# Residual chain of normalised convolutions, quantised convolution, box filter, Hilbert mixing

A Trainium2 kernel in raw Bass, and a series of changes to it. Each change is traced through the code, then its result is given.

The kernel collects operations in one `Queue` per engine and plays each queue on its engine at the end. An operation may increment a named semaphore through `do`, and the token it returns becomes a `wait_ge` where a later operation lists it, unless that queue has already waited for as much; `step` chains operations one after another, and `barrier` makes every queue wait for all counts. The work runs in phases that pass whole images through DRAM: a shifted convolution into `x1`, a quantised convolution into `x2`, a box filter of width 17 into `x3`, then the Hilbert and mixing stage. Inside the quantised-convolution and box-filter phases, `load` fills a ring of `xin` buffers some tiles ahead while the scalar, vector, pool and tensor engines work on earlier windows. A buffer is refilled behind two waits, one on the stores counted in its `sd` semaphore and one on the last statistics instruction of the tile it held.

## The inputs

The reference program's inputs, by name, type and shape:

~~~text
x: float32 [4, 16, 512, 512]
L0_conv_blk1_w1: float32 [1, 3, 5, 5]
L0_conv_blk1_b1: float32 [1]
L0_conv_blk1_w2: float32 [1, 3, 5, 5]
L0_conv_blk1_b2: float32 [1]
L0_conv_blk1_w3: float32 [1, 3, 5, 5]
L0_conv_blk1_b3: float32 [1]
L0_conv_blk1_a: float32 []
L0_conv_blk1_b: float32 []
L0_conv_blk1_c: float32 []
L0_conv_blk2_w1: float32 [1, 3, 5, 5]
L0_conv_blk2_b1: float32 [1]
L0_conv_blk2_w2: float32 [1, 3, 5, 5]
L0_conv_blk2_b2: float32 [1]
L0_conv_blk2_w3: float32 [1, 3, 5, 5]
L0_conv_blk2_b3: float32 [1]
L0_conv_blk2_a: float32 []
L0_conv_blk2_b: float32 []
L0_conv_blk2_c: float32 []
L1_conv_weight_int8: float32 [16, 16, 3, 3]
L1_conv_scale_weight: float32 [16]
L1_conv_bias: float32 [16]
L3_conv_w_real: float32 [16, 16, 3, 3]
L3_conv_w_imag: float32 [16, 16, 3, 3]
L3_conv_b_real: float32 [16]
L3_conv_b_imag: float32 [16]
~~~

## The kernel

This version passes the check below. Parts that the changes do not touch are left out, as marked.

~~~python
from contextlib import ExitStack
import numpy as np
import concourse.bass as bass
from concourse import mybir
F32 = mybir.dt.float32
F16 = mybir.dt.float16
ALU = mybir.AluOpType
ACT = mybir.ActivationFunctionType
AX = mybir.AxisListType
NB, NC, NH, NW = 4, 16, 512, 512
PAD = 8
PW = NW + 2 * PAD
RW = 2 * PW
DX = [-8, -4, -2, -1, 0, 1, 2, 4, 8]
GS = 32.0
YS = 1024.0
WS = 1024.0
NPIX = 2 * NH * NW
MAGIC = 12582912.0
def split16(a):
    hi = a.astype(np.float16)
    return hi, (a - hi.astype(np.float64)).astype(np.float16)
def constants():
    c = {}
    def refl(v):
        return -v if v < 0 else (2 * (NH - 1) - v if v >= NH else v)
# ... lines 27 to 100 left out
    def __init__(self, sem):
        self.sem, self.n = sem, 0
    def add(self, inc):
        self.n += inc
        return (self, self.n)
class Queue:
    def __init__(self):
        self.ops, self.seen = [], {}
    def wait(self, *tokens):
        for t in tokens:
            if t is None:
                continue
            count, value = t
            if self.seen.get(id(count), 0) < value:
                self.seen[id(count)] = value
                self.ops.append(lambda e, s=count.sem, v=value: e.wait_ge(s, v))
    def do(self, fn, count=None, inc=1, waits=()):
        self.wait(*waits)
        if count is None:
            self.ops.append(fn)
            return None
        self.ops.append(lambda e: fn(e).then_inc(count.sem, inc))
        return count.add(inc)
    def play(self, eng):
        for op in self.ops:
            op(eng)
def build(nc, a, k, out):
    x = a["x"]
    xs = nc.dram_tensor("xs", (NB, NC // 2, NH, 2, RW), F16).ap()
    ys = nc.dram_tensor("ys", (NB, NC // 2, NH, 2, RW), F16).ap()
    x1 = nc.dram_tensor("x1", (NB, NH, NC, NW), F32).ap()
    x2 = nc.dram_tensor("x2", (NB, NH, NC, NW), F32).ap()
    x3 = nc.dram_tensor("x3", (NB, NH, NC, NW), F32).ap()
    mom = nc.dram_tensor("mom", (NB, 4, 3, NC, NW), F32).ap()
    def dram(t, off, ap):
        return bass.AP(tensor=t.tensor, offset=t.offset + off, ap=ap)
    top = ExitStack()
    with top:
        counts = []
        def count(name):
            counts.append(Count(top.enter_context(nc.semaphore(name))))
            return counts[-1]
# ... lines 143 to 146 left out
        def step(name, fn):
            last[0] = queues[name].do(fn, ch[name], 16 if name == "sp" else 1, [last[0]])
            return last[0]
        def barrier():
            tokens = [(c, c.n) for c in counts if c.n]
            for q in queues.values():
                q.wait(*tokens)
            last[0] = None
        def phase(fn):
            with ExitStack() as ctx:
                fn(ctx)
        def sb(ctx, name, shape, dt):
            return ctx.enter_context(nc.sbuf_tensor(name, shape, dt))
        def ps(ctx, name, shape, dt=F32):
            return ctx.enter_context(nc.psum_tensor(name, shape, dt))
# ... lines 162 to 194 left out
        def inverse(tot, c2, col):
            step("dve", lambda e: e.tensor_scalar(c2[:, 1:2], tot, 1e-30, None, ALU.max))
            step("act", lambda e: e.activation(c2[:, 2:3], c2[:, 1:2], ACT.Sqrt))
            step("dve", lambda e: e.reciprocal(c2[:, 3:4], c2[:, 2:3]))
            step("dve", lambda e: e.tensor_scalar(col[:, 0:1], c2[:, 3:4], WS, None, ALU.mult))
            step("dve", lambda e: e.reciprocal(col[:, 1:2], col[:, 0:1]))
        def weights0(ctx):
# ... lines 202 to 222 left out
            yield
            dve.wait(loaded)
            pe.wait(loaded)
            for blk in range(2):
                for d, runs in enumerate([[(2, 0, 5)], [(1, 0, 2), (4, 2, 1), (6, 3, 2)], [(0, 0, 2), (4, 2, 1), (7, 3, 2)]]):
# ... lines 228 to 246 left out
            for blk in range(2):
# ... lines 248 to 251 left out
                step("dve", lambda e, blk=blk: e.tensor_reduce(cbias[:, blk:blk + 1], c2[:, 4:7], AX.X, ALU.add))
                dve.wait(t3)
                for var in range(3):
                    step("dve", lambda e, var=var, blk=blk: e.tensor_scalar(
# ... lines 256 to 260 left out
        def weights13(ctx, psum):
# ... lines 262 to 286 left out
            def tt(o, i0, i1, op):
                return step("dve", lambda e: e.tensor_tensor(o, i0, i1, op))
            def ts(o, i0, s, op=ALU.mult, s2=None, op2=None):
                if op2 is None:
                    return step("dve", lambda e: e.tensor_scalar(o, i0, s, s2, op))
                return step("dve", lambda e: e.tensor_scalar(o, i0, s, s2, op, op2))
            def six(u_r, u_i, outs):
                ts(outs[0], u_r[:, :, 1], 1.0)
                ts(outs[1], u_i[:, :, 1], -1.0)
                tt(outs[2], u_r[:, :, 0], u_r[:, :, 2], ALU.add)
                tt(outs[3], u_i[:, :, 0], u_i[:, :, 2], ALU.add)
                ts(outs[3], outs[3], -1.0)
                tt(outs[4], u_i[:, :, 0], u_i[:, :, 2], ALU.subtract)
                tt(outs[5], u_r[:, :, 0], u_r[:, :, 2], ALU.subtract)
            def part0():
                pe.wait(loaded)
                step("pe", lambda e: e.matmul(p1[:, 0:432], rep[:, :], w16[:, :, :].rearrange("p j n -> p (j n)"), start=True, stop=True))
            def part1():
                dve.wait(loaded)
                step("dve", lambda e: e.tensor_copy(rp[:, :, :].rearrange("p j n -> p (j n)"), p1[:, 0:432]))
                step("dve", lambda e: e.memset(qf[:, :, :], 0.0))
# ... lines 308 to 329 left out
            def part2():
                step("pe", lambda e: e.matmul(p1[:, 0:1], ones[:, :], c2[:, 0:1], start=True, stop=True))
# ... lines 332 to 354 left out
            def apart(fn):
                def run():
                    other, last[0] = last[0], chain[0]
                    pe.wait(other)
                    fn()
                    chain[0], last[0] = last[0], other
                return run
            yield [apart(fn) for fn in (part0, part1, part2, part3)]
        def norm_input(ctx):
# ... lines 364 to 373 left out
            d = f_t[0][:, 0:1]
            def load(i):
                b, g = divmod(i, 8)
                src = x[b, 2 * g:2 * g + 2].rearrange("c (p r) w -> p c (r w)", r=4)
                tok[i] = sp.do(lambda e: e.dma_start(xin[i % 2][:, :, :], src), ld[i % 2], 16, [lo_t.get(i - 2)])
            def views(i):
                xr = xin[i % 2][:, :, :].rearrange("p c (r w) -> p c r w", w=NW)
                return xr, [h[:, :, l, PAD:PAD + NW].rearrange("p (r c) w -> p c r w", c=2) for l in range(2)]
            def v0(i):
                for j in range(8):
                    t = dve.do(lambda e, j=j: e.bn_stats(st[:, j, :], xin[i % 2][:, j // 4, 512 * (j % 4):512 * (j % 4) + 512]), a_bn, 1, [tok[i]])
                last[0] = t
                step("dve", lambda e: e.bn_aggr(m[:, 0, :], st[:, :, :].rearrange("p a b -> p (a b)")))
            def p0(i):
                step("pe", lambda e: e.matmul(p1[:, 0:1], ones[:, :], m[:, :, 0], start=True, stop=True))
            def v1(i):
                step("dve", lambda e: e.tensor_scalar(mm[:, 0:1], p1[:, 0:1], 1.0 / 128, None, ALU.mult))
                step("dve", lambda e: e.tensor_tensor(d, m[:, :, 0], mm[:, 0:1], ALU.subtract))
                step("dve", lambda e: e.scalar_tensor_tensor(d, d, d, m[:, :, 1], ALU.mult, ALU.add))
            def p1_(i):
                step("pe", lambda e: e.matmul(p1[:, 1:2], ones[:, :], d, start=True, stop=True))
            def v2(i):
                step("dve", lambda e: e.tensor_scalar(f_t[1][:, 0:1], p1[:, 1:2], 1.0 / 128, None, ALU.mult))
                root(f_t[1][:, 0:1], rstd[:, 0:1], 1, eps5)
                t = step("dve", lambda e: e.tensor_scalar(mm[:, 1:2], rstd[:, 0:1], GS, None, ALU.mult))
                xv = xin[i % 2][:, :, :].rearrange("p c n -> p (c n)")
                g_t[i] = dve.do(lambda e: e.tensor_scalar(xv, xv, mm[:, 0:1], mm[:, 1:2], ALU.subtract, ALU.mult), a_g, 1, [t])
                last[0] = g_t[i]
            def s2(i):
                xr, (hi, lo) = views(i)
                hi_t[i] = act.do(lambda e: e.activation(hi, xr, ACT.Copy), a_hi, 1, [g_t[i], (sd, sd.n) if sd.n else None])
            def v3(i):
                xr, (hi, lo) = views(i)
                lo_t[i] = dve.do(lambda e: e.tensor_tensor(lo, xr, hi, ALU.subtract), a_lo, 1, [hi_t[i]])
            def s3(i):
                hv = h[:, :, :, :].rearrange("p r l w -> p (r l) w")
                pool.do(lambda e: e.tensor_copy(hv[:, :, 0:PAD], hv[:, :, 2 * PAD:PAD:-1]), a_pad, 1, [lo_t[i]])
                t = pool.do(lambda e: e.tensor_copy(hv[:, :, PAD + NW:PW], hv[:, :, PW - PAD - 2:PW - 2 * PAD - 2:-1]), a_pad, 1)
                b, g = divmod(i, 8)
                dst = xs[b, g].rearrange("(p r) c w -> p (r c w)", r=4)
                xs_t[i] = sp.do(lambda e: e.dma_start(dst, h[:, :, :, :].rearrange("p r l w -> p (r l w)")), sd, 16, [t])
# ... lines 415 to 418 left out
        with ExitStack() as ctx:
# ... lines 420 to 422 left out
            NU = NB * 16
# ... lines 424 to 436 left out
                def more():
                    other, last[0] = last[0], cell[0]
                    t = next(w0, None)
                    cell[0], last[0] = last[0], other
                    return t
# ... lines 442 to 463 left out
            def place(u):
                blk, r = divmod(u, NU)
                b, pq = divmod(r, 16)
                return blk, b, pq // 2, pq % 2
            def load(u):
                blk, b, p, half = place(u)
                src = ys if blk else xs
                buf, c = win[u % 3], ld[u % 3]
                near = range(max(0, p - 1), min(8, p + 2))
                waits = [pe_t.get(u - 3)]
                if blk:
                    waits += [ys_t[16 * b + 2 * g + q] for g in near for q in range(2)]
                else:
                    waits += [xs_t[8 * b + g] for g in near]
                if u < 3:
                    waits += [sel_free if u == 0 else drained]
                for j in range(4):
                    chn = 2 * p - 1 + j
                    chn = 1 if chn < 0 else (NC - 2 if chn >= NC else chn)
                    base = src[b, chn // 2, :, chn % 2, :]
                    one = (0, 0) if half == 0 else (NH - 32, 15)
                    r0, k0 = (8, 1) if half == 0 else (16 * 16 - 8, 0)
                    dst = buf[32 * j:32 * j + 32, :, :]
                    sp.do(lambda e, dst=dst, base=base, r0=r0, k0=k0: e.dma_start(
                        dst[:, k0:k0 + 15, :], dram(base, 2 * r0 * RW, [[2 * RW, 32], [32 * RW, 15], [1, RW]])), c, 16, waits)
                    tok[u] = sp.do(lambda e, dst=dst, base=base, one=one: e.dma_start(
                        dst[:, one[1], :], dram(base, 2 * one[0] * RW, [[2 * RW, 32], [1, RW]])), c, 16)
            def rows(t, u, j, m, row, chan):
                blk, b, p, half = place(u)
                return dram(t, b * NC * NH * NW + (2 * p + m) * chan + (256 * half + 16 * j) * row,
                            [[row, 16], [64 * row, 4], [1, NW]])
            def xwin(u):
                return xa[u % 2][:, 0, :].rearrange("p (g w) -> p g w", w=NW)
            def load_res(u):
                s = sd[1][u % 2]
                waits = [mm_t.get(u - 2), (s, s.n) if s.n else lo_t[8 * NB - 2 + u % 2]]
                for j, m in ((j, m) for j in range(4) for m in range(2)):
                    xtok[u] = sp.do(lambda e, j=j, m=m: e.dma_start(
                        xwin(u)[32 * j + m:32 * j + 32:2, :, :], rows(x, u, j, m, NW, NH * NW)), xd[u % 2], 16, waits)
            def products(u, g):
                blk, b, p, half = place(u)
                n = 4 * u + g
                pg, buf = pp[:, n % 4, :], win[u % 3]
                pe.wait(tok[u], ev_t.get(n - 4))
                for di, dx in enumerate(DX):
                    for z, (wl, xl) in enumerate(((0, 0), (0, 1), (1, 0))):
# ... lines 510 to 524 left out
            def halves(u, g):
                n, s = 4 * u + g, sd[0][u % 2]
                y, tl = yt[u % 2], tt_[n % 3]
                hi, lo = y[:, g, 0, PAD:PAD + NW], y[:, g, 1, PAD:PAD + NW]
                th = dve.do(lambda e: e.tensor_scalar(hi, tl[:, :], YS, None, ALU.mult), c_hi, 1,
                            [ev_t[n], (s, s.n) if u >= 2 and g == 0 else None])
                out_t[n] = dve.do(lambda e: e.scalar_tensor_tensor(lo, tl[:, :], YS, hi, ALU.mult, ALU.subtract), c_lo, 1, [th])
# ... lines 532 to 541 left out
            def total(u, g):
                blk, b, p, half = place(u)
                n, xw, tl = 4 * u + g, xwin(u), tt_[(4 * u + g) % 3]
                out_t[n] = dve.do(lambda e: e.tensor_tensor(xw[:, g, :], tl[:, :], xw[:, g, :], ALU.add), c_lo, 1, [ev_t[n], xtok[u]])
                return dve.do(lambda e: e.bn_stats(st[:, 4 * half + g, :], xw[:, g, :]), c_hi, 1, [out_t[n], agg[0]])
            def send_x1(u, t):
                blk, b, p, half = place(u)
                r, xw = u - NU, xwin(u)
                flat = xw.rearrange("p g w -> p (g w)")
                dve.do(lambda e: e.tensor_reduce(x1max[:, r:r + 1], flat, AX.X, ALU.max), c_hi, 1, [t])
                mm_t[u] = dve.do(lambda e: e.tensor_reduce(x1min[:, r:r + 1], flat, AX.X, ALU.min), c_hi, 1, [t])
                if half == 1:
                    agg[0] = dve.do(lambda e: e.bn_aggr(mv1[:, r // 2, :], st[:, :, :].rearrange("p a b -> p (a b)")), c_hi, 1, [t])
                for j, m in ((j, m) for j in range(4) for m in range(2)):
                    sp.do(lambda e, j=j, m=m: e.dma_start(
                        rows(x1, u, j, m, NC * NW, NW), xw[32 * j + m:32 * j + 32:2, :, :]), sd[1][u % 2], 16,
                        [out_t[4 * u + 3]])
            load(0)
            load(1)
            pe.wait(drained)
            act.wait(drained)
            for u in range(2 * NU):
                blk, b, p, half = place(u)
                nxt = (u + 1) // 2 + 2
                if blk and u + 2 < 2 * NU:
                    load(u + 2)
                for g in range(4):
                    between = ()
                    if nxt < 8 * NB and g // 2 == half:
                        between = stages[(g + 2) % 4]
                        between[0](nxt)
# ... lines 573 to 590 left out
                if not blk:
                    load(u + 2)
                if half == 0 and nxt + 2 < 8 * NB:
                    load_x(nxt + 2)
            barrier()
# ... lines 596 to 598 left out
        hil = sb(top, "f_hil", [128, 2, 2, 2, 260], F16)
        phi = sb(top, "f_phi", [128, 64, 128], F16)
        id16 = sb(top, "f_id", [128, 128], F16)
        bmov = sb(top, "f_bm", [2, 512], F32)
        fc = count("f_const")
        fc_t = sp.do(lambda e: e.dma_start(chs[:, :, :], k["chs"]), fc, 16)
        fc_t = sp.do(lambda e: e.dma_start(cs[:, :, :, :], dram(k["cs"], 0, [[0, 128], [1, 1024]])), fc, 16)
        fc_t = sp.do(lambda e: e.dma_start(hil[:, :, :, :, :], k["hil"]), fc, 16)
        fc_t = sp.do(lambda e: e.dma_start(phi[:, :, :], k["phi"]), fc, 16)
        fc_t = sp.do(lambda e: e.dma_start(id16[:, :], k["id16"]), fc, 16)
        fc_t = sp.do(lambda e: e.dma_start(bmov[:, :], k["bmov"].rearrange("a b c -> a (b c)")), fc, 16)
        def own(dst, tab, tmp):
            mine = pt[:, 8:16]
            each = bass.AP(tensor=mine.tensor, offset=mine.offset, ap=[list(mine.ap[0]), [0, NB], [1, 8]])
            step("dve", lambda e: e.tensor_tensor(tmp[:, 0:32].rearrange("p (b g) -> p b g", g=8),
                                                  tab[:, 0:32].rearrange("p (b g) -> p b g", g=8), each, ALU.mult))
            return step("dve", lambda e: e.tensor_reduce(dst, tmp[:, 0:32].rearrange("p (b g) -> p b g", g=8), AX.X, ALU.add))
        @phase
        def _(ctx):
            id32 = sb(ctx, "d_id", [128, 128], F32)
            mx = sb(ctx, "d_mx", [128, 2, 32], F32)
            mxt = sb(ctx, "d_mxt", [64, 1], F32)
            mxd = sb(ctx, "d_mxd", [64, 64], F32)
            sm = sb(ctx, "d_sm", [128, 40], F32)
            qm = sb(ctx, "d_qm", [128, 4], F32)
            qr = sb(ctx, "d_qr", [128, 4], F32)
            qb = sb(ctx, "d_qb", [128, 4], F32)
            p1 = ps(ctx, "d_p", [128, 512])
            pp = ps(ctx, "d_pp", [128, 4, 512])
            G = 5
            NG = 17
            NXD = 6
            xin = [sb(ctx, f"d_x{i}", [128, G, NW], F32) for i in range(NXD)]
            qt = [sb(ctx, f"d_q{i}", [128, G, NW + 2], F16) for i in range(2)]
            tq = [sb(ctx, f"d_t{i}", [128, NW], F32) for i in range(3)]
            te = [sb(ctx, f"d_e{i}", [128, NW], F32) for i in range(3)]
            st = [sb(ctx, f"d_st{i}", [128, 85, 6], F32) for i in range(2)]
            mv = sb(ctx, "d_mv", [128, 4, 3, 2], F32)
            ld = [count(f"d_ld{i}") for i in range(NXD)]
            sd = [count(f"d_sd{i}") for i in range(NXD)]
            d_n, d_q, d_pe, d_act, d_x, d_bn = (count("d_" + n) for n in ("n", "q", "pe", "act", "x", "bn"))
            step("sp", lambda e: e.dma_start(id32[:, :], k["id32"]))
            spread(mv1, p1, 32)
            root(f_t[1][:, 0:32], rstd[:, 0:32], 32, eps5)
            for t_, (tab, op, sg) in enumerate(((x1max, ALU.max, 1.0), (x1min, ALU.min, -1.0))):
                tv = tab[:, :].rearrange("p (u h) -> p u h", h=2)
                step("dve", lambda e, t_=t_, tv=tv, op=op: e.tensor_reduce(mx[:, t_, :], tv, AX.X, op))
                step("dve", lambda e, t_=t_, sg=sg: e.tensor_scalar(mx[:, t_, :], mx[:, t_, :], sg, None, ALU.mult))
# ... lines 647 to 649 left out
            step("pe", lambda e: e.matmul(p1[:, 0:64], ones[0:64, :], mxd[:, :], start=True, stop=True))
            tmp, big = f_t[0], f_t[1]
            step("dve", lambda e: e.tensor_tensor(big[:, 0:32], p1[:, 0:32], mean[:, 0:32], ALU.subtract))
            step("dve", lambda e: e.tensor_tensor(big[:, 32:64], p1[:, 32:64], mean[:, 0:32], ALU.add))
            for z in range(2):
# ... lines 655 to 659 left out
            step("dve", lambda e: e.tensor_tensor(sm[:, 3:4], swq[:, 0:1], sm[:, 1:2], ALU.mult))
            own(qm[:, :], mean, tmp)
            own(qr[:, :], rstd, tmp)
            step("dve", lambda e: e.scalar_tensor_tensor(qb[:, :], qm[:, :], -1.0, qr[:, :], ALU.mult, ALU.mult))
            for i in range(2):
                step("dve", lambda e, i=i: e.memset(qt[i][:, :, 0:1], 0.0))
                step("dve", lambda e, i=i: e.memset(qt[i][:, :, NW + 1:NW + 2], 0.0))
            ready = last[0]
            NI = NB * NG
            x_t, pe_t, ev_t, q_t, o_t = {}, {}, {}, {}, {}
            agg_t = {}
            def load(i):
                b, g = divmod(i, NG)
                src = dram(x1[b], 6 * G * g * NC * NW, [[NW, 128], [6 * NC * NW, G], [1, NW]])
                return sp.do(lambda e: e.dma_start(xin[i % NXD][:, :, :], src), ld[i % NXD], 16,
                             [(sd[i % NXD], sd[i % NXD].n) if i >= NXD else None, x_t.get(G * (i - NXD + 1) - 1)])
            tok = {z: load(z) for z in range(3)}
            for q_ in (dve, pe, act, pool):
                q_.wait(ready)
            def scale_in(n):
                i, w_ = divmod(n, G)
                b = i // NG
                t3, xw, w = tq[n % 3], xin[i % NXD][:, w_, :], [tok[i], q_t.get(n - 3)]
                if w_ == 2:
                    n_t[n] = dve.do(lambda e: e.tensor_scalar(t3[:, :], xw, qr[:, b:b + 1], qb[:, b:b + 1], ALU.mult, ALU.add), d_q, 1, w)
                else:
                    n_t[n] = act.do(lambda e: e.activation(t3[:, :], xw, ACT.Identity, bias=qb[:, b:b + 1], scale=qr[:, b:b + 1]), d_n, 1, w)
            def whole(n):
                t3 = tq[n % 3]
                r_t[n] = dve.do(lambda e: e.tensor_scalar(t3[:, :], t3[:, :], MAGIC, MAGIC + 127.0, ALU.add, ALU.min), d_q, 1, [n_t[n]])
            def clip(n):
                i, w_ = divmod(n, G)
                t3, qw = tq[n % 3], qt[i % 2][:, w_, 1:NW + 1]
                q_t[n] = dve.do(lambda e: e.tensor_scalar(qw, t3[:, :], MAGIC - 127.0, -MAGIC, ALU.max, ALU.add), d_q, 1,
                                [r_t[n], pe_t.get(i - 2)])
            def convolve(n):
                i, w_ = divmod(n, G)
                qi, pg = qt[i % 2], pp[:, n % 4, :]
                pe.wait(q_t[n], ev_t.get(n - 4))
                for dx in range(3):
                    for wl in range(2):
                        pe_t[i] = pe.do(lambda e, dx=dx, wl=wl: e.matmul(
                            pg, wq[:, wl, dx, :], qi[:, w_, dx:dx + NW], start=(dx == 0 and wl == 0), stop=(dx == 2 and wl == 1)),
                            d_pe if (dx, wl) == (2, 1) else None)
                c_t[n] = pe_t[i]
            def add(n):
                i, w_ = divmod(n, G)
                b, g = divmod(i, NG)
                xi, e3, pg = xin[i % NXD], te[n % 3], pp[:, n % 4, :]
                xw = xi[:, w_, :]
                ev_t[n] = act.do(lambda e: e.activation(e3[:, :], pg, ACT.Identity, bias=swq[:, 1:2], scale=sm[:, 3:4]),
                                 d_act, 1, [c_t[n], o_t.get(n - 3)])
                o_t[n] = pool.do(lambda e: e.tensor_tensor(xw, e3[:, :], xw, ALU.add), d_x, 1, [ev_t[n], q_t[n]])
                if w_ == G - 1:
                    base = x2[b]
                    sp.do(lambda e: e.dma_start(
                        dram(base, (6 * G * g + 1) * NC * NW, [[NW, 96], [6 * NC * NW, G], [1, NW]]), xi[16:112, :, :]),
                        sd[i % NXD], 16, [o_t[n]])
                    if g == 0:
                        sp.do(lambda e: e.dma_start(dram(base, 0, [[NW, 16], [1, NW]]), xi[0:16, 0, :]), sd[i % NXD], 16)
                    if g == NG - 1:
                        sp.do(lambda e: e.dma_start(dram(base, 511 * NC * NW, [[NW, 16], [1, NW]]), xi[112:128, G - 1, :]), sd[i % NXD], 16)
            def measure(n):
                i, w_ = divmod(n, G)
                b, g = divmod(i, NG)
                s, xw = st[b % 2], xin[i % NXD][:, w_, :]
                x_t[n] = dve.do(lambda e: e.bn_stats(s[:, G * g + w_, :], xw), d_bn, 1, [o_t[n], agg_t.get(b - 2)])
                if (g, w_) == (NG - 1, G - 1):
                    for z, (s0, s1) in enumerate(((0, 85), (0, 1), (84, 85))):
                        agg_t[b] = dve.do(lambda e, z=z, s0=s0, s1=s1: e.bn_aggr(
                            mv[:, b, z, :], s[:, s0:s1, :].rearrange("p a b -> p (a b)")), d_bn, 1, [x_t[n]])
            c_t, n_t, r_t = {}, {}, {}
            NT = G * NI
            for n in range(-2, NT + 4):
                if 0 <= n + 2 < NT:
                    scale_in(n + 2)
                if 0 <= n + 1 < NT:
                    whole(n + 1)
                if n >= 4:
                    measure(n - 4)
                if 0 <= n + 1 < NT:
                    clip(n + 1)
                if 0 <= n < NT:
                    convolve(n)
                if 2 <= n < NT + 2:
                    add(n - 2)
                i, w_ = divmod(n, G)
                if n >= 0 and w_ == 1 and i + 3 < NI:
                    tok[i + 3] = load(i + 3)
            barrier()
            own_v = sb(ctx, "d_own", [128, 4, 2], F32)
            w8 = pt[:, 16:24]
            rhs = f_t[0]
            step("dve", lambda e: e.tensor_scalar(own_v[:, :, :], mv[:, :, 0, :], pt[:, 24:25], None, ALU.mult))
            for z in (1, 2):
                step("dve", lambda e, z=z: e.scalar_tensor_tensor(own_v[:, :, :], mv[:, :, z, :], pt[:, 24 + z:25 + z], own_v[:, :, :], ALU.mult, ALU.add))
            for b in range(NB):
                step("dve", lambda e, b=b: e.tensor_scalar(rhs[:, 8 * b:8 * b + 8], w8, own_v[:, b, 0:1], None, ALU.mult))
            step("pe", lambda e: e.matmul(p1[:, 0:32], ones[:, :], rhs[:, 0:32], start=True, stop=True))
            step("dve", lambda e: e.tensor_copy(mean[:, 0:32], p1[:, 0:32]))
            own(qm[:, :], mean, f_t[1])
            step("dve", lambda e: e.tensor_tensor(qm[:, :], own_v[:, :, 0], qm[:, :], ALU.subtract))
            step("dve", lambda e: e.tensor_tensor(qm[:, :], qm[:, :], qm[:, :], ALU.mult))
            step("dve", lambda e: e.tensor_tensor(qm[:, :], qm[:, :], own_v[:, :, 1], ALU.add))
            for b in range(NB):
                step("dve", lambda e, b=b: e.tensor_scalar(rhs[:, 8 * b:8 * b + 8], w8, qm[:, b:b + 1], None, ALU.mult))
            step("pe", lambda e: e.matmul(p1[:, 0:32], ones[:, :], rhs[:, 0:32], start=True, stop=True))
            step("dve", lambda e: e.tensor_copy(f_t[1][:, 0:32], p1[:, 0:32]))
            root(f_t[1][:, 0:32], rstd[:, 0:32], 32, eps5)
            step("dve", lambda e: e.tensor_scalar(rstd[:, 0:32], rstd[:, 0:32], GS, None, ALU.mult))
            barrier()
        @phase
        def _(ctx):
            band = sb(ctx, "e_band", [128, 144], F16)
            hcs = sb(ctx, "e_hcs", [128, 4, 32], F32)
            nb = sb(ctx, "e_nb", [128, 32], F32)
            NXE = 8
            xin = [sb(ctx, f"e_x{i}", [128, 4, NW], F32) for i in range(NXE)]
            gt = [sb(ctx, f"e_g{i}", [128, 4, NW], F32) for i in range(2)]
            hl = [sb(ctx, f"e_hl{i}", [128, 2, 4, NW], F16) for i in range(3)]
            v0 = [sb(ctx, f"e_v0{i}", [128, NW], F32) for i in range(2)]
            vl = [sb(ctx, f"e_vl{i}", [128, 2, 4, NW], F16) for i in range(2)]
            st = [sb(ctx, f"e_st{i}", [128, 4, 6], F32) for i in range(2)]
            mo = [sb(ctx, f"e_mo{i}", [128, NW], F32) for i in range(2)]
            mv3 = sb(ctx, "e_mv", [128, 64, 2], F32)
            pv = ps(ctx, "e_pv", [128, 4, 512])
            po = ps(ctx, "e_po", [128, 3, 512])
            pm = ps(ctx, "e_pm", [128, 512])
            ld = [count(f"e_ld{i}") for i in range(NXE)]
            sd = [count(f"e_sd{i}") for i in range(NXE)]
            ms = [count(f"e_ms{i}") for i in range(2)]
            e_g, e_hi, e_lo, e_pv, e_vh, e_vl, e_po, e_x, e_bn, e_pm, e_mo = (
                count("e_" + n) for n in ("g", "hi", "lo", "pv", "vh", "vl", "po", "xx", "bn", "pm", "mo"))
            step("sp", lambda e: e.dma_start(band[:, :], k["band"]))
            step("sp", lambda e: e.dma_start(hcs[:, :, :], k["hcs"]))
            step("dve", lambda e: e.scalar_tensor_tensor(nb[:, :], mean[:, 0:32], -1.0, rstd[:, 0:32], ALU.mult, ALU.mult))
            for q_ in (pe, act):
                q_.wait(last[0])
            NI = NB * NC
            lo_t, v_t, vlo_t, po_t, x_t, bn_t, pm_t, mo_t = ({} for _ in range(8))
            pv_t, vlo0_t = {}, {}
            def load(i):
                b, c = divmod(i, NC)
                src = dram(x2, (b * NH * NC + c) * NW, [[NC * NW, 128], [128 * NC * NW, 4], [1, NW]])
                return sp.do(lambda e: e.dma_start(xin[i % NXE][:, :, :], src), ld[i % NXE], 16,
                             [(sd[i % NXE], sd[i % NXE].n) if i >= NXE else None, bn_t.get(i - NXE)])
            def cols(j):
                return max(0, 128 * j - 8), min(512, 128 * j + 136)
            tok = {z: load(z) for z in range(4)}
            def prepare(i):
                b, c = divmod(i, NC)
                t_ = 8 * b + c // 2
                xi, g, h = xin[i % NXE], gt[i % 2], hl[i % 3]
                t = act.do(lambda e: e.activation(g[:, :, :], xi[:, :, :], ACT.Identity, bias=nb[:, t_:t_ + 1], scale=rstd[:, t_:t_ + 1]),
                           e_g, 1, [tok[i], lo_t.get(i - 2)])
                t = act.do(lambda e: e.activation(h[:, 0], g[:, :, :], ACT.Copy), e_hi, 1, [t, v_t.get(i - 3)])
                lo_t[i] = pool.do(lambda e: e.tensor_tensor(h[:, 1], g[:, :, :], h[:, 0], ALU.subtract), e_lo, 1, [t])
            def first(i):
                h, v = hl[i % 3], vl[i % 2]
                for wb in range(4):
                    n = 4 * i + wb
                    pg = pv[:, n % 4, :]
                    pe.wait(lo_t[i], pv_t.get(n - 4))
                    for hb in range(4):
                        c0, c1 = cols(hb)
                        for l in range(2):
                            t = pe.do(lambda e, pg=pg, hb=hb, l=l, wb=wb, c0=c0, c1=c1: e.matmul(
                                pg[:, c0:c1], h[:, l, hb, 128 * wb:128 * wb + 128], band[:, c0 - 128 * hb + 8:c1 - 128 * hb + 8],
                                start=(hb == 0 and l == 0), stop=(hb == 3 and l == 1), skip_group_check=True),
                                e_pv if (hb, l) == (3, 1) else None)
                    if wb == 3:
                        v_t[i] = t
                    t1 = act.do(lambda e, pg=pg, wb=wb: e.activation(v[:, 0, wb, :], pg, ACT.Copy, scale=1.0 / 17), e_vh, 1,
                                [t, po_t.get(i - 2)])
                    if wb == 0:
                        pv_t[n] = act.do(lambda e, pg=pg: e.activation(v0[i % 2][:, :], pg, ACT.Copy, scale=1.0 / 17), e_vh, 1,
                                         [vlo0_t.get(i - 2)])
                        vlo0_t[i] = pool.do(lambda e: e.tensor_tensor(v[:, 1, 0, :], v0[i % 2][:, :], v[:, 0, 0, :], ALU.subtract),
                                            e_lo, 1, [pv_t[n]])
                        continue
                    pv_t[n] = dve.do(lambda e, pg=pg, wb=wb: e.scalar_tensor_tensor(
                        v[:, 1, wb, :], pg, 1.0 / 17, v[:, 0, wb, :], ALU.mult, ALU.subtract), e_vl, 1, [t1])
                vlo_t[i] = pv_t[4 * i + 3]
            def second(i):
                b, c = divmod(i, NC)
                xi, v, s = xin[i % NXE], vl[i % 2], st[i % 2]
                for hb in range(4):
                    n = 4 * i + hb
                    pg = po[:, n % 3, :]
                    pe.wait(vlo_t[i], vlo0_t[i], x_t.get(n - 3))
                    for wb in range(4):
                        c0, c1 = cols(wb)
                        for l in range(2):
                            t = pe.do(lambda e, pg=pg, hb=hb, l=l, wb=wb, c0=c0, c1=c1: e.matmul(
                                pg[:, c0:c1], v[:, l, wb, 128 * hb:128 * hb + 128], band[:, c0 - 128 * wb + 8:c1 - 128 * wb + 8],
                                start=(wb == 0 and l == 0), stop=(wb == 3 and l == 1), skip_group_check=True),
                                e_po if (wb, l) == (3, 1) else None)
                    if hb == 3:
                        po_t[i] = t
                    x_t[n] = dve.do(lambda e, pg=pg, hb=hb: e.scalar_tensor_tensor(
                        xi[:, hb, :], pg, 1.0 / (17 * GS), xi[:, hb, :], ALU.mult, ALU.add), e_x, 1, [t])
                    for h_ in ([hb - 1] if hb else []) + ([3] if hb == 3 else []):
                        t = dve.do(lambda e, h_=h_: e.bn_stats(s[:, h_, :], xi[:, h_, :]), e_bn, 1, [x_t[4 * i + h_], bn_t.get(i - 2)])
                bn_t[i] = dve.do(lambda e: e.bn_aggr(mv3[:, i, :], s[:, :, :].rearrange("p a b -> p (a b)")), e_bn, 1, [t])
            def third(i):
                b, c = divmod(i, NC)
                xi = xin[i % NXE]
                pe.wait(x_t[4 * i + 3], mo_t.get(i - 1))
                for hb in range(4):
                    pm_t[i] = pe.do(lambda e, hb=hb: e.matmul(pm[32 * hb:32 * hb + 32, :], hcs[:, hb, :], xi[:, hb, :],
                                                              start=True, stop=True, tile_position=(0, 32 * hb)),
                                    e_pm if hb == 3 else None)
                mo_t[i] = act.do(lambda e: e.activation(mo[i % 2][:, :], pm[:, :], ACT.Copy), e_mo, 1,
                                 [pm_t[i], (ms[i % 2], ms[i % 2].n) if i >= 2 else None])
                dst = dram(x3, (b * NH * NC + c) * NW, [[NC * NW, 128], [128 * NC * NW, 4], [1, NW]])
                sp.do(lambda e: e.dma_start(dst, xi[:, :, :]), sd[i % NXE], 16, [x_t[4 * i + 3], pm_t[i]])
                for t in range(3):
                    sp.do(lambda e, t=t: e.dma_start(mom[b, :, t, c, :], mo[i % 2][t:t + 97:32, :]), ms[i % 2], 16, [mo_t[i]])
            prepare(0)
            prepare(1)
            for z in range(NI + 2):
                if z < NI:
                    first(z)
                if z + 2 < NI:
                    prepare(z + 2)
                if 1 <= z <= NI:
                    second(z - 1)
                if z >= 2:
                    third(z - 2)
                if z + 4 < NI:
                    tok[z + 4] = load(z + 4)
            barrier()
            spread(mv3, pv[:, 0, :], 64)
            mi, vi = mean[:, :].rearrange("p (g c) -> p g c", c=2), f_t[1][:, :].rearrange("p (g c) -> p g c", c=2)
            m32, v32, d32 = f_t[2][:, 0:32], f_t[3][:, 0:32], f_t[4][:, 0:32]
            step("dve", lambda e: e.tensor_tensor(m32, mi[:, :, 0], mi[:, :, 1], ALU.add))
            step("dve", lambda e: e.tensor_tensor(d32, mi[:, :, 0], mi[:, :, 1], ALU.subtract))
            step("dve", lambda e: e.tensor_tensor(v32, vi[:, :, 0], vi[:, :, 1], ALU.add))
            step("dve", lambda e: e.tensor_tensor(d32, d32, d32, ALU.mult))
# ... lines 899 to 905 left out
        def _(ctx):
# ... lines 907 to 909 left out
            NXF = 10
            xin = [sb(ctx, f"f_x{i}", [128, NW], F32) for i in range(NXF)]
            sx = sb(ctx, "f_sx", [48, NB, 4, NW], F32)
            gt = [sb(ctx, f"f_g{i}", [128, NW], F32) for i in range(3)]
# ... lines 914 to 927 left out
            P = ps(ctx, "f_P", [128, 3, 512])
# ... lines 929 to 933 left out
            f_g, f_hi, f_lo, f_tp_, f_gt, f_qp_, f_qh_, f_ql, f_pe, f_kp_, f_k, f_y0_, f_tt, f_add, f_o, f_w, f_mt_ = (
                count("f_" + n) for n in ("cg", "chi", "clo", "ctp", "cgt", "cqp", "cqh", "cql", "cpe", "ckp", "ck",
                                          "cy0", "ct", "cadd", "co", "cw", "cmt"))
            dve.wait(fc_t)
            step("dve", lambda e: e.memset(one[:, :], 1.0))
            step("dve", lambda e: e.tensor_scalar(ci[:, :, :, :], cs[:, :, :, :], sv[:, 1:2], None, ALU.mult))
# ... lines 940 to 944 left out
            for q_ in (dve, pe, act, pool):
                q_.wait(ready)
            items = [("sum", b, 0) for b in range(NB)] + [("row", b, ht) for ht in range(64) for b in range(NB)]
            NI = len(items)
            hl_free, gT_free, qh_free, tp_free, qp_free, kp_free, g_t, hi_t = ({} for _ in range(8))
            k_t, y_t, t_t, p_t, add_t, o_t = ({} for _ in range(6))
            lo_t, gT_t, ql_t, mt_t, mt_free, e_t, mw_free = ({} for _ in range(7))
            def load(i):
                kind, b, ht = items[i]
                if kind == "sum":
                    src = dram(mom[b], 0, [[NW, 48], [48 * NW, 4], [1, NW]])
                    return sp.do(lambda e: e.dma_start(sx[:, b, :, :], src), sl[b], 16)
                src = dram(x3[b], 128 * ht * NW, [[NW, 128], [1, NW]])
                return sp.do(lambda e: e.dma_start(xin[i % NXF][:, :], src), ld[i % NXF], 16,
                             [(sd[i % NXF], sd[i % NXF].n) if sd[i % NXF].n else None])
# ... lines 960 to 975 left out
            def par(v):
                return v.rearrange("p (i a) -> p a i", a=2)
            def rows_of(i):
                return 48 if items[i][0] == "sum" else 128
# ... lines 980 to 990 left out
            def high(i):
                n = rows_of(i)
                g, h = gt[i % 3], hl[i % 5]
                hi_t[i] = act.do(lambda e: e.activation(h[0:n, 0], par(g[0:n, :]), ACT.Copy), f_hi, 1, [g_t[i], hl_free.get(i - 5)])
            def low(i):
                n = rows_of(i)
                g, h = gt[i % 3], hl[i % 5]
                lo_t[i] = dve.do(lambda e: e.tensor_tensor(h[0:n, 1], par(g[0:n, :]), h[0:n, 0], ALU.subtract), f_lo, 1, [hi_t[i]])
            def turn(i):
                n = rows_of(i)
                h, T = hl[i % 5], gT[i % 2]
                tv = tp[:, i % 2, :].rearrange("p (z n) -> p z n", n=128)
                pe.wait(lo_t[i], tp_free.get(i - 2))
                for z in range(8):
                    l, pi, kx = z // 4, z // 2 % 2, z % 2
# ... lines 1006 to 1010 left out
            def hilbert(i):
                n = rows_of(i)
                T, qq = gT[i % 2], qh[i % 3]
                pe.wait(gT_t[i], qp_free.get(i - 1))
                for a_ in range(2):
                    for z, (xl, wl, kx) in enumerate((xl, wl, kx) for kx in range(2) for xl, wl in ((0, 0), (1, 0), (0, 1))):
# ... lines 1017 to 1025 left out
            def mix(i):
# ... lines 1027 to 1032 left out
                kv = kp[:, 0:8]
                pe.wait(ql_t[i], lo_t[i], mt_t[ht] if kind == "row" else None, kp_free.get(i - 1))
                def mq(l, c0, c1):
                    return qq[0:n, l, :, c0:c1].rearrange("p a c -> p c a")
# ... lines 1037 to 1058 left out
                extra = []
                pe.wait(y_t.get(i - 1))
                if kind == "row":
                    pe.wait(e_t[b])
                    extra = [(phi[:, ht, :], es[:, b, :])]
                    if ht == 0:
                        extra.append((blhs[:, :], bmov[:, :]))
                t0 = product(0, 0, 1, extra)
                pe.wait(t_t.get(i - 1))
                tc = product(1, 2, 3)
                ts_ = product(2, 4, 5)
# ... lines 1070 to 1133 left out
        def _(e):
            sp.play(e)
        @blk.scalar
        def _(e):
            act.play(e)
        @blk.vector
        def _(e):
            dve.play(e)
        @blk.gpsimd
        def _(e):
            pool.play(e)
        @blk.tensor
        def _(e):
            pe.play(e)
def kernel(**inputs):
# ... lines 1149 to 1152 left out
    for group, aps, pre in ((inputs, a, "in_"), (constants(), k, "const_")):
        for name, v in group.items():
# ... lines 1155 to 1158 left out
            aps[name] = nc.dram_tensor(pre + name, v.shape, mybir.dt.from_np(v.dtype), kind="ExternalInput").ap()
    out = nc.dram_tensor("out", (NB, NC, NH, NW), F32, kind="ExternalOutput").ap()
# ... lines 1161 to 1164 left out
~~~

## The check

Each version is built for the chip and then run in the instruction-level simulator with its race detector on. The run must end, and the outputs must be finite and agree with the reference within bounds. A version can fail by a data race (a PSUM bank conflict among them), a semaphore race, a deadlock, NaN or inf, wrong values, a read of memory that it has not written, or a refusal by the build. The simulator fills memory that was never written with NaN and refuses most reads of bytes that still belong to an earlier tile.

## Change 1, to the kernel above

~~~diff
--- before.py
+++ after.py
@@ -608,10 +608,8 @@
         fc_t = sp.do(lambda e: e.dma_start(id16[:, :], k["id16"]), fc, 16)
         fc_t = sp.do(lambda e: e.dma_start(bmov[:, :], k["bmov"].rearrange("a b c -> a (b c)")), fc, 16)
         def own(dst, tab, tmp):
-            mine = pt[:, 8:16]
-            each = bass.AP(tensor=mine.tensor, offset=mine.offset, ap=[list(mine.ap[0]), [0, NB], [1, 8]])
-            step("dve", lambda e: e.tensor_tensor(tmp[:, 0:32].rearrange("p (b g) -> p b g", g=8),
-                                                  tab[:, 0:32].rearrange("p (b g) -> p b g", g=8), each, ALU.mult))
+            for b in range(NB):
+                step("dve", lambda e, b=b: e.tensor_tensor(tmp[:, 8 * b:8 * b + 8], tab[:, 8 * b:8 * b + 8], pt[:, 8:16], ALU.mult))
             return step("dve", lambda e: e.tensor_reduce(dst, tmp[:, 0:32].rearrange("p (b g) -> p b g", g=8), AX.X, ALU.add))
         @phase
         def _(ctx):
@@ -627,7 +625,7 @@
             pp = ps(ctx, "d_pp", [128, 4, 512])
             G = 5
             NG = 17
-            NXD = 6
+            NXD = 4
             xin = [sb(ctx, f"d_x{i}", [128, G, NW], F32) for i in range(NXD)]
             qt = [sb(ctx, f"d_q{i}", [128, G, NW + 2], F16) for i in range(2)]
             tq = [sb(ctx, f"d_t{i}", [128, NW], F32) for i in range(3)]
@@ -673,7 +671,7 @@
                 src = dram(x1[b], 6 * G * g * NC * NW, [[NW, 128], [6 * NC * NW, G], [1, NW]])
                 return sp.do(lambda e: e.dma_start(xin[i % NXD][:, :, :], src), ld[i % NXD], 16,
                              [(sd[i % NXD], sd[i % NXD].n) if i >= NXD else None, x_t.get(G * (i - NXD + 1) - 1)])
-            tok = {z: load(z) for z in range(3)}
+            tok = {0: load(0), 1: load(1)}
             for q_ in (dve, pe, act, pool):
                 q_.wait(ready)
             def scale_in(n):
@@ -744,8 +742,8 @@
                 if 2 <= n < NT + 2:
                     add(n - 2)
                 i, w_ = divmod(n, G)
-                if n >= 0 and w_ == 1 and i + 3 < NI:
-                    tok[i + 3] = load(i + 3)
+                if n >= 0 and w_ == 1 and i + 2 < NI:
+                    tok[i + 2] = load(i + 2)
             barrier()
             own_v = sb(ctx, "d_own", [128, 4, 2], F32)
             w8 = pt[:, 16:24]
@@ -777,7 +775,6 @@
             xin = [sb(ctx, f"e_x{i}", [128, 4, NW], F32) for i in range(NXE)]
             gt = [sb(ctx, f"e_g{i}", [128, 4, NW], F32) for i in range(2)]
             hl = [sb(ctx, f"e_hl{i}", [128, 2, 4, NW], F16) for i in range(3)]
-            v0 = [sb(ctx, f"e_v0{i}", [128, NW], F32) for i in range(2)]
             vl = [sb(ctx, f"e_vl{i}", [128, 2, 4, NW], F16) for i in range(2)]
             st = [sb(ctx, f"e_st{i}", [128, 4, 6], F32) for i in range(2)]
             mo = [sb(ctx, f"e_mo{i}", [128, NW], F32) for i in range(2)]
@@ -797,7 +794,7 @@
                 q_.wait(last[0])
             NI = NB * NC
             lo_t, v_t, vlo_t, po_t, x_t, bn_t, pm_t, mo_t = ({} for _ in range(8))
-            pv_t, vlo0_t = {}, {}
+            pv_t = {}
             def load(i):
                 b, c = divmod(i, NC)
                 src = dram(x2, (b * NH * NC + c) * NW, [[NC * NW, 128], [128 * NC * NW, 4], [1, NW]])
@@ -831,12 +828,6 @@
                         v_t[i] = t
                     t1 = act.do(lambda e, pg=pg, wb=wb: e.activation(v[:, 0, wb, :], pg, ACT.Copy, scale=1.0 / 17), e_vh, 1,
                                 [t, po_t.get(i - 2)])
-                    if wb == 0:
-                        pv_t[n] = act.do(lambda e, pg=pg: e.activation(v0[i % 2][:, :], pg, ACT.Copy, scale=1.0 / 17), e_vh, 1,
-                                         [vlo0_t.get(i - 2)])
-                        vlo0_t[i] = pool.do(lambda e: e.tensor_tensor(v[:, 1, 0, :], v0[i % 2][:, :], v[:, 0, 0, :], ALU.subtract),
-                                            e_lo, 1, [pv_t[n]])
-                        continue
                     pv_t[n] = dve.do(lambda e, pg=pg, wb=wb: e.scalar_tensor_tensor(
                         v[:, 1, wb, :], pg, 1.0 / 17, v[:, 0, wb, :], ALU.mult, ALU.subtract), e_vl, 1, [t1])
                 vlo_t[i] = pv_t[4 * i + 3]
@@ -846,7 +837,7 @@
                 for hb in range(4):
                     n = 4 * i + hb
                     pg = po[:, n % 3, :]
-                    pe.wait(vlo_t[i], vlo0_t[i], x_t.get(n - 3))
+                    pe.wait(vlo_t[i], x_t.get(n - 3))
                     for wb in range(4):
                         c0, c1 = cols(wb)
                         for l in range(2):
~~~

The change splits own into one multiply per batch, sets NXD to 4 with loads two tiles ahead, and drops v0 so that the vector engine writes all of vl's low halves. Two things are to be checked: whether each load's waits cover the last store and bn_stats on its xin buffer, and whether vlo_t[i] alone covers every write of vl that second reads.

`load(i + 2)` is queued at n = 5i + 1 and, with `NXD = 4`, reuses the buffer of tile i − 2, whose last window is 5i − 6. `add` queued that tile's stores at n = 5i − 4, and `measure` its last bn_stats at n = 5i − 2. So `sd[i % NXD].n` counts every store, and the `x_t` lookup returns a token. That bn_stats waited for `o_t`, and the pool add behind it waited for `q_t`, so the scaling read and the add are covered too.

In `first`, all four low halves now come from the vector engine, each adding one to `e_vl`. `vlo_t[i]` is the fourth, value 4(i + 1), and the engine's queue is strict FIFO, so it covers all four. Each of them waited for `t1`, which covers the high halves. The rewrite of `vl` is held by `po_t.get(i - 2)` on the scalar write.

In `own`, four multiplies of eight columns fill the 32 that `tensor_reduce` reads, chained by `step`.

Verdict: it passes the check.

Result: the version passed the check.

## Change 2, on top of change 1

~~~diff
--- before.py
+++ after.py
@@ -775,6 +775,7 @@
             xin = [sb(ctx, f"e_x{i}", [128, 4, NW], F32) for i in range(NXE)]
             gt = [sb(ctx, f"e_g{i}", [128, 4, NW], F32) for i in range(2)]
             hl = [sb(ctx, f"e_hl{i}", [128, 2, 4, NW], F16) for i in range(3)]
+            v0 = [sb(ctx, f"e_v0{i}", [128, NW], F32) for i in range(2)]
             vl = [sb(ctx, f"e_vl{i}", [128, 2, 4, NW], F16) for i in range(2)]
             st = [sb(ctx, f"e_st{i}", [128, 4, 6], F32) for i in range(2)]
             mo = [sb(ctx, f"e_mo{i}", [128, NW], F32) for i in range(2)]
@@ -794,7 +795,7 @@
                 q_.wait(last[0])
             NI = NB * NC
             lo_t, v_t, vlo_t, po_t, x_t, bn_t, pm_t, mo_t = ({} for _ in range(8))
-            pv_t = {}
+            pv_t, vlo0_t = {}, {}
             def load(i):
                 b, c = divmod(i, NC)
                 src = dram(x2, (b * NH * NC + c) * NW, [[NC * NW, 128], [128 * NC * NW, 4], [1, NW]])
@@ -828,6 +829,12 @@
                         v_t[i] = t
                     t1 = act.do(lambda e, pg=pg, wb=wb: e.activation(v[:, 0, wb, :], pg, ACT.Copy, scale=1.0 / 17), e_vh, 1,
                                 [t, po_t.get(i - 2)])
+                    if wb == 0:
+                        pv_t[n] = act.do(lambda e, pg=pg: e.activation(v0[i % 2][:, :], pg, ACT.Copy, scale=1.0 / 17), e_vh, 1,
+                                         [vlo0_t.get(i - 2)])
+                        vlo0_t[i] = pool.do(lambda e: e.tensor_tensor(v[:, 1, 0, :], v0[i % 2][:, :], v[:, 0, 0, :], ALU.subtract),
+                                            e_lo, 1, [pv_t[n]])
+                        continue
                     pv_t[n] = dve.do(lambda e, pg=pg, wb=wb: e.scalar_tensor_tensor(
                         v[:, 1, wb, :], pg, 1.0 / 17, v[:, 0, wb, :], ALU.mult, ALU.subtract), e_vl, 1, [t1])
                 vlo_t[i] = pv_t[4 * i + 3]
@@ -837,7 +844,7 @@
                 for hb in range(4):
                     n = 4 * i + hb
                     pg = po[:, n % 3, :]
-                    pe.wait(vlo_t[i], x_t.get(n - 3))
+                    pe.wait(vlo_t[i], vlo0_t[i], x_t.get(n - 3))
                     for wb in range(4):
                         c0, c1 = cols(wb)
                         for l in range(2):
~~~

The change brings back v0: for wb == 0 the scalar engine makes a float32 copy of the PSUM block, and pool subtracts to form the low half of vl. Two things are to be checked: whether pv_t orders both scalar reads of a pv bank before the matmul that reuses it, and whether vlo0_t orders pool's accesses to v0 and vl against their next users.

For `wb == 0` the scalar engine reads the `pv` bank twice, into `v[:, 0, 0, :]` and then into `v0[i % 2]`, both counted on `e_vh`. A tile adds five to that count, so the first read leaves 5i + 1 and the second, `pv_t[4 * i]`, 5i + 2. The matmul that reuses the bank waits for this through `pv_t.get(n - 4)`, and `continue` keeps the vector engine off the bank. In the other three blocks the vector read waits for `t1`, and its own token is `pv_t[n]`.

Pool's subtraction waits for `pv_t[n]`, behind both scalar writes, and `second` waits for `vlo0_t[i]` beside `vlo_t[i]`. The next write of the same `v0` waits for `vlo0_t.get(i - 2)`. The next write of `v[:, 0, 0, :]`, which pool read, waits for `po_t.get(i - 2)`, and those matmuls had waited for `vlo0_t`. Pool's next low half follows that scalar write. `e_lo` also serves `prepare`, but both kinds of increment come from pool's one queue.

Verdict: it passes the check.

Result: the version passed the check.

## Change 3, to the kernel above

~~~diff
--- before.py
+++ after.py
@@ -627,7 +627,7 @@
             pp = ps(ctx, "d_pp", [128, 4, 512])
             G = 5
             NG = 17
-            NXD = 6
+            NXD = 4
             xin = [sb(ctx, f"d_x{i}", [128, G, NW], F32) for i in range(NXD)]
             qt = [sb(ctx, f"d_q{i}", [128, G, NW + 2], F16) for i in range(2)]
             tq = [sb(ctx, f"d_t{i}", [128, NW], F32) for i in range(3)]
@@ -673,7 +673,7 @@
                 src = dram(x1[b], 6 * G * g * NC * NW, [[NW, 128], [6 * NC * NW, G], [1, NW]])
                 return sp.do(lambda e: e.dma_start(xin[i % NXD][:, :, :], src), ld[i % NXD], 16,
                              [(sd[i % NXD], sd[i % NXD].n) if i >= NXD else None, x_t.get(G * (i - NXD + 1) - 1)])
-            tok = {z: load(z) for z in range(3)}
+            tok = {0: load(0), 1: load(1)}
             for q_ in (dve, pe, act, pool):
                 q_.wait(ready)
             def scale_in(n):
@@ -744,8 +744,8 @@
                 if 2 <= n < NT + 2:
                     add(n - 2)
                 i, w_ = divmod(n, G)
-                if n >= 0 and w_ == 1 and i + 3 < NI:
-                    tok[i + 3] = load(i + 3)
+                if n >= 0 and w_ == 0 and i + 2 < NI:
+                    tok[i + 2] = load(i + 2)
             barrier()
             own_v = sb(ctx, "d_own", [128, 4, 2], F32)
             w8 = pt[:, 16:24]
~~~

The change sets NXD to 4, preloads two tiles instead of three, and issues load(i + 2) at w_ == 0 in place of load(i + 3) at w_ == 1. Two things are to be checked: whether x_t holds the last bn_stats token of tile i - 2 when load(i + 2) is emitted, and whether sd[i % NXD].n then counts all stores of that tile.

With four buffers tile i + 2 takes the buffer of tile i − 2, and `load` asks `x_t` for window 5(i − 1) − 1 = 5i − 6. `measure(n - 4)` queues that window at n = 5i − 2, and the load is queued at n = 5i. For the first reuse, tile 4 at n = 10, window 4 was measured at n = 8. The token exists. Its bn_stats waited for `o_t`, and the pool add waited for `q_t`, so the earlier reads on the scalar, vector and pool engines lie behind it.

`add(n - 2)` reaches window 5i − 6 at n = 5i − 4 and there queues the tile's stores, with the edge stores of `g == 0` and `g == NG - 1`. At n = 5i `sd[i % NXD].n` counts them all, 32 for tile 0, and only the full sum releases the load.

The prologue loads tiles 0 and 1, n = 0 loads tile 2, and every later tile is loaded once, eight passes before `scale_in` first indexes its `tok`.

Verdict: it passes the check.

Result: the version passed the check.

## Change 4, on top of change 2

~~~diff
--- before.py
+++ after.py
@@ -674,22 +674,19 @@
             tok = {0: load(0), 1: load(1)}
             for q_ in (dve, pe, act, pool):
                 q_.wait(ready)
-            def scale_in(n):
+            def quantise(n):
                 i, w_ = divmod(n, G)
                 b = i // NG
-                t3, xw, w = tq[n % 3], xin[i % NXD][:, w_, :], [tok[i], q_t.get(n - 3)]
+                t3, xw, qw = tq[n % 3], xin[i % NXD][:, w_, :], qt[i % 2][:, w_, 1:NW + 1]
                 if w_ == 2:
-                    n_t[n] = dve.do(lambda e: e.tensor_scalar(t3[:, :], xw, qr[:, b:b + 1], qb[:, b:b + 1], ALU.mult, ALU.add), d_q, 1, w)
+                    t = dve.do(lambda e: e.tensor_scalar(t3[:, :], xw, qr[:, b:b + 1], qb[:, b:b + 1], ALU.mult, ALU.add),
+                               d_q, 1, [tok[i], q_t.get(n - 3)])
                 else:
-                    n_t[n] = act.do(lambda e: e.activation(t3[:, :], xw, ACT.Identity, bias=qb[:, b:b + 1], scale=qr[:, b:b + 1]), d_n, 1, w)
-            def whole(n):
-                t3 = tq[n % 3]
-                r_t[n] = dve.do(lambda e: e.tensor_scalar(t3[:, :], t3[:, :], MAGIC, MAGIC + 127.0, ALU.add, ALU.min), d_q, 1, [n_t[n]])
-            def clip(n):
-                i, w_ = divmod(n, G)
-                t3, qw = tq[n % 3], qt[i % 2][:, w_, 1:NW + 1]
+                    t = act.do(lambda e: e.activation(t3[:, :], xw, ACT.Identity, bias=qb[:, b:b + 1], scale=qr[:, b:b + 1]),
+                               d_n, 1, [tok[i], q_t.get(n - 3)])
+                t = dve.do(lambda e: e.tensor_scalar(t3[:, :], t3[:, :], MAGIC, MAGIC + 127.0, ALU.add, ALU.min), d_q, 1, [t])
                 q_t[n] = dve.do(lambda e: e.tensor_scalar(qw, t3[:, :], MAGIC - 127.0, -MAGIC, ALU.max, ALU.add), d_q, 1,
-                                [r_t[n], pe_t.get(i - 2)])
+                                [t, pe_t.get(i - 2)])
             def convolve(n):
                 i, w_ = divmod(n, G)
                 qi, pg = qt[i % 2], pp[:, n % 4, :]
@@ -726,23 +723,20 @@
                     for z, (s0, s1) in enumerate(((0, 85), (0, 1), (84, 85))):
                         agg_t[b] = dve.do(lambda e, z=z, s0=s0, s1=s1: e.bn_aggr(
                             mv[:, b, z, :], s[:, s0:s1, :].rearrange("p a b -> p (a b)")), d_bn, 1, [x_t[n]])
-            c_t, n_t, r_t = {}, {}, {}
+            c_t = {}
             NT = G * NI
-            for n in range(-2, NT + 4):
-                if 0 <= n + 2 < NT:
-                    scale_in(n + 2)
-                if 0 <= n + 1 < NT:
-                    whole(n + 1)
-                if n >= 4:
-                    measure(n - 4)
-                if 0 <= n + 1 < NT:
-                    clip(n + 1)
-                if 0 <= n < NT:
+            quantise(0)
+            for n in range(NT + 4):
+                if n + 1 < NT:
+                    quantise(n + 1)
+                if n < NT:
                     convolve(n)
                 if 2 <= n < NT + 2:
                     add(n - 2)
+                if n >= 4:
+                    measure(n - 4)
                 i, w_ = divmod(n, G)
-                if n >= 0 and w_ == 1 and i + 2 < NI:
+                if w_ == 1 and i + 2 < NI:
                     tok[i + 2] = load(i + 2)
             barrier()
             own_v = sb(ctx, "d_own", [128, 4, 2], F32)
@@ -771,7 +765,7 @@
             band = sb(ctx, "e_band", [128, 144], F16)
             hcs = sb(ctx, "e_hcs", [128, 4, 32], F32)
             nb = sb(ctx, "e_nb", [128, 32], F32)
-            NXE = 8
+            NXE = 6
             xin = [sb(ctx, f"e_x{i}", [128, 4, NW], F32) for i in range(NXE)]
             gt = [sb(ctx, f"e_g{i}", [128, 4, NW], F32) for i in range(2)]
             hl = [sb(ctx, f"e_hl{i}", [128, 2, 4, NW], F16) for i in range(3)]
~~~

The change merges scale_in, whole and clip into quantise, issued one window ahead, moves measure after add, and lowers NXE from 8 to 6. Two things are to be checked: whether quantise's waits protect tq and qt against their earlier readers in the new order, and whether load(z + 4) waits for the store and bn_aggr of the tile that last held its xin buffer.

In `quantise(n)` the first write of `tq[n % 3]` waits for `q_t.get(n - 3)`, the clip that last read that buffer, queued three calls earlier. The rounding and the clip each wait for the token `t` in front of them. The clip writes `qt[i % 2]` behind `pe_t.get(i - 2)`. Tile i is first quantised at n = 5i − 1, while the last convolve of tile i − 2, window 5i − 6, was queued at n = 5i − 6, so `pe_t` holds that tile's final token.

`measure` still queues window 5i − 6 at n = 5i − 2, before `load(i + 2)` at n = 5i + 1 asks for it.

With `NXE = 6`, tile z + 4 takes the buffer of tile z − 2. `third(z - 2)` queues that tile's store earlier in the same pass, so `sd[i % NXE].n` counts it, and `second(z - 2)` set `bn_t[z - 2]` one pass before. The store waits for `x_t[4 * i + 3]` and `pm_t[i]`, so the vector update and the tensor engine's read are behind it.

Verdict: it passes the check.

Result: the version passed the check.

## Change 5, on top of change 2

~~~diff
--- before.py
+++ after.py
@@ -742,7 +742,7 @@
                 if 2 <= n < NT + 2:
                     add(n - 2)
                 i, w_ = divmod(n, G)
-                if n >= 0 and w_ == 1 and i + 2 < NI:
+                if n >= 0 and w_ == 0 and i + 2 < NI:
                     tok[i + 2] = load(i + 2)
             barrier()
             own_v = sb(ctx, "d_own", [128, 4, 2], F32)
~~~

The change issues load(i + 2) of the quantised-convolution phase one window earlier, at w_ == 0 instead of w_ == 1, with NXD still 4. Two things are to be checked: whether measure has recorded in x_t the last window of tile i - 2 before that point, and whether add has by then emitted every store that sd[i % NXD].n must count.

One pass of the loop queues `measure(n - 4)`, then `add(n - 2)`, then the load. At n = 5i the load is for tile i + 2, and with four buffers the tile it displaces is i − 2, windows 5i − 10 to 5i − 6. Window 5i − 6 is measured when n − 4 = 5i − 6, at n = 5i − 2. `x_t` therefore holds it two passes before the lookup; tile 4, for instance, asks for window 4 at n = 10, and that window was measured at n = 8.

The stores of a tile are queued inside `add` when `w_ == G - 1`, here window 5i − 6, at n = 5i − 4. The tile's main store and any edge store for `g == 0` or `g == NG - 1` each add 16 in that one call. At n = 5i the count `sd[i % NXD].n` is complete, and the load waits for its full value.

Tile i + 2 is first read by `scale_in(5i + 10)` at n = 5i + 8, so `tok[i + 2]` is set eight passes before.

Verdict: it passes the check.

Result: the version passed the check.

## Change 6, to the kernel above

~~~diff
--- before.py
+++ after.py
@@ -773,7 +773,7 @@
             band = sb(ctx, "e_band", [128, 144], F16)
             hcs = sb(ctx, "e_hcs", [128, 4, 32], F32)
             nb = sb(ctx, "e_nb", [128, 32], F32)
-            NXE = 8
+            NXE = 6
             xin = [sb(ctx, f"e_x{i}", [128, 4, NW], F32) for i in range(NXE)]
             gt = [sb(ctx, f"e_g{i}", [128, 4, NW], F32) for i in range(2)]
             hl = [sb(ctx, f"e_hl{i}", [128, 2, 4, NW], F16) for i in range(3)]
~~~

The change lowers NXE from 8 to 6, so the box-filter phase rotates through six xin buffers while load still runs four tiles ahead. Two things are to be checked: whether third(z - 2) has emitted its store before load(z + 4) reads sd[i % NXE].n, and whether bn_t and that store's waits cover every engine's last read of the reused buffer.

In pass z the loop calls `first(z)`, `prepare(z + 2)`, `second(z - 1)`, `third(z - 2)` and then `load(z + 4)`. With six buffers tile z + 4 takes the buffer of tile z − 2, the tile whose store `third` has just queued. So `sd[i % NXE].n` counts that store, and the load waits until it has left the buffer. The first reuse is tile 6 at z = 2, the first pass in which `third` runs; tiles 4 and 5 go to fresh buffers.

The buffer's readers are the scalar engine in `prepare`, the vector update and bn_stats in `second`, the matmuls of `third`, and the store. The store waits for `x_t[4 * i + 3]` and `pm_t[i]`, which covers the update and the matmuls. The update's own matmuls read data that descends from `lo_t[i]`, hence from the scalar read. `bn_t[z - 2]`, set in pass z − 1, is a bn_aggr that waits for the last bn_stats on the vector engine's FIFO queue. No reader is left outside the two waits.

Verdict: it passes the check.

Result: the version passed the check.

## Change 7, on top of change 2

~~~diff
--- before.py
+++ after.py
@@ -625,7 +625,7 @@
             pp = ps(ctx, "d_pp", [128, 4, 512])
             G = 5
             NG = 17
-            NXD = 4
+            NXD = 6
             xin = [sb(ctx, f"d_x{i}", [128, G, NW], F32) for i in range(NXD)]
             qt = [sb(ctx, f"d_q{i}", [128, G, NW + 2], F16) for i in range(2)]
             tq = [sb(ctx, f"d_t{i}", [128, NW], F32) for i in range(3)]
~~~

The change raises NXD from 4 to 6, adding two xin buffers and their ld and sd semaphores, while loads stay two tiles ahead. Two things are to be checked: whether the added buffers and semaphores fit within what SBUF and the core provide, and whether load's x_t and sd waits follow the new rotation for every tile with i >= NXD.

Two more buffers of 5 × 512 × 4 = 10,240 bytes bring the `xin` ring to 61,440 bytes a partition and the whole phase to under 90,000. The box-filter phase, which stands beside the same `top` tensors after this one is released, takes over 130,000 in the version it starts from, so SBUF has the room. `ld` and `sd` grow from eight semaphores to twelve. The kernel printed at the top declares those same twelve with `NXD = 6`, and every other `count(...)` line is the same, so the core's 256 are not exceeded.

`load(j)` is queued at n = 5(j − 2) + 1 = 5j − 9. For j ≥ 6 its buffer last held tile j − 6, and the lookup asks for window 5(j − 5) − 1 = 5j − 26. `measure` queued that window at n = 5j − 22, and `add` the tile's stores at n = 5j − 24. Both waits are real and name the displaced tile: for tile 6, at n = 21, they are window 4 and a count of 32.

Verdict: it passes the check.

Result: the version passed the check.

## Change 8, to the kernel above

~~~diff
--- before.py
+++ after.py
@@ -744,8 +744,8 @@
                 if 2 <= n < NT + 2:
                     add(n - 2)
                 i, w_ = divmod(n, G)
-                if n >= 0 and w_ == 1 and i + 3 < NI:
-                    tok[i + 3] = load(i + 3)
+                if n >= 0 and w_ == 0 and i + 2 < NI:
+                    tok[i + 2] = load(i + 2)
             barrier()
             own_v = sb(ctx, "d_own", [128, 4, 2], F32)
             w8 = pt[:, 16:24]
~~~

The change makes the steady loop issue load(i + 2) at w_ == 0 instead of load(i + 3) at w_ == 1, and leaves NXD and the prologue's three loads as they are. Two things are to be checked: whether any two DMA writes to one xin buffer are ordered by a wait, and whether tok[i] covers the last write to its buffer before scale_in reads it.

The prologue `tok = {z: load(z) for z in range(3)}` queues the loads of tiles 0, 1 and 2. The loop's test `n >= 0 and w_ == 0` first holds at n = 0, where i = 0, and calls `load(2)` a second time. Both loads write `xin[2]`. In the second, `i >= NXD` is 2 >= 6 and gives no `sd` wait, and `x_t.get` is asked for 5 × (2 − 6 + 1) − 1 = −16, which gives None. `add` first runs at n = 2, so nothing stands between the two on the `sp` queue.

The Trainium skill, on its page "DMA: Bandwidth & Descriptors", states that two DMAs on one queue are not ordered in their writes; only a wait on the first one's completion orders them. These two writes of one buffer race.

The second place holds: `tok[2]` becomes the second load's token, 32 on `ld[2]`, which covers both. Both copy the same rows of `x1`, so on a chip the bytes would come out the same; it is the race detector's rule that is broken.

Verdict: it fails with a data race.

Result: the version failed with a data race.

~~~text
RaceCondition: Single-core race (core 0)
WRITE(d_x2) without proper synchronization with prior op WRITE(d_x2) that updates d_ld2 to 16, but this WRITE only waited on d_ld2 >= 0. Both are SDMA packets (numbered per (queue, engine) ring, over the whole run, in the order their producers registered them): prior is packets on HWDGE queue of SP (qSPDynamicHW) engines 0,1,2,3,4,5,6,7,8,9,10,11,12,13,14,15 (#2406 on engine 0); current is packets on HWDGE queue of SP (qSPDynamicHW) engines 0,1,2,3,4,5,6,7,8,9,10,11,12,13,14,15 (#2407 on engine 0): same ring (engine 0), but no packet from #2406 up to (not including) #2407 carries DMB or WB, an [cut]
[cut]
~~~
